# A change to a kernel

A Trainium2 kernel in raw Bass. Each change is traced through the code before it is run; then its result is given, and at the end why.

## The inputs

The reference program's inputs, by name, type and shape:

~~~text
x: float32 [3125, 64]
src: int32 [103125]
dst: int32 [103125]
edge_attr_64: float32 [103125, 64]
L0_gnn_enc_node_w: float32 [64, 64]
L0_gnn_enc_node_b: float32 [64]
L0_gnn_enc_edge_w: float32 [64, 64]
L0_gnn_enc_edge_b: float32 [64]
L0_gnn_ln_g: float32 [4, 64]
L0_gnn_ln_b: float32 [4, 64]
L0_gnn_mlp1_w: float32 [4, 64, 128]
L0_gnn_mlp1_b: float32 [4, 128]
L0_gnn_mlp_ln_g: float32 [4, 128]
L0_gnn_mlp_ln_b: float32 [4, 128]
L0_gnn_mlp2_w: float32 [4, 128, 64]
L0_gnn_mlp2_b: float32 [4, 64]
L0_gnn_t: float32 [4]
~~~

## The kernel

This version passes the check below. Parts that the changes do not touch are left out, as marked.

~~~python
import concourse.bass as bass
from concourse import mybir
from contextlib import ExitStack
P = 128
F = 64
HID = 128
LAYERS = 4
NODES = 3125
EDGES = 103125
NT = -(-NODES // P)
NP_ROWS = NT * P
HALVES = 2
CH = 1024
KT = CH // P
BANK = 512
SLOTS = 3
XS = 4
SQ = 32
NSQ = CH // SQ
FB = F // SQ
NSTORE = P // SQ
EA = -(-EDGES // HALVES)
EB = EDGES - EA
COLS = -(-EA // BANK) * BANK
NBLK = -(-COLS // CH)
TAIL = [512, 512, 256, 128, 128]
WIDTHS = [CH] * ((COLS - sum(TAIL)) // CH) + TAIL
STARTS = [sum(WIDTHS[:_c]) for _c in range(len(WIDTHS))]
NCH = len(WIDTHS)
ROWS = P // HALVES
RC = COLS // ROWS
SKIP = (COLS - EA) // P
BOUNDARY_ROW = NBLK * CH * HALVES
ZERO_ROW = BOUNDARY_ROW + 1
TABLE_ROWS = BOUNDARY_ROW + 2
EPS_MSG = 1e-7
LN_EPS = 1e-5
BIG = 1.5e38
FAR = 1 << 20
GROUPS = [(0, 3), (3, 4), (7, 4), (11, 4), (15, 4), (19, 4), (23, 2)]
NG = len(GROUPS)
TG = 4
H0_GROUPS = [(0, 7), (7, 7), (14, 7), (21, 4)]
KEY_SLOTS = 3
KEEP_CHUNKS = 2
KEEP_SLOTS = 2
NKEEP = -(-NCH // KEEP_CHUNKS)
GB = 5
PIECES_1H = NT // GB
SPLIT = 2
PARTS = [(0, SPLIT), (SPLIT, PIECES_1H)]
HOT_SLOTS = 2
BIT_SLOTS = 3
FIRST_CHOSEN = [c for c in range(NCH) if c % 2 == 0 and 4 <= c <= 48]
CHOSEN = [c for c in range(NCH) if c < 2 or (c % 2 == 0 or c % 8 == 5) and 4 <= c <= 48]
BUILD_SLOT = {0: 50, 1: 52}
BANKS = sorted(set(FIRST_CHOSEN + CHOSEN), key=lambda c: BUILD_SLOT.get(c, c))
BANK_SLOTS = [BUILD_SLOT.get(c, c) for c in BANKS]
NB1H = len(BANKS)
PART_SCALE = [2.0 ** 14, 2.0 ** 13, 2.0 ** 11, 2.0 ** 7, 2.0 ** -1]
BANK_COLS = HALVES * BANK
SUB = NB1H * BANK_COLS // P
assert ROWS * RC == COLS and sum(n for _, n in GROUPS) == NT and sum(n for _, n in H0_GROUPS) == NT
def width(c):
    return WIDTHS[c]
def tiles(c):
    return width(c) // P
def first_tile(c):
    return SKIP if c == 0 else 0
def chosen(layer):
    return FIRST_CHOSEN if layer == 0 else CHOSEN
def bank_of(c):
    return BANKS.index(c)
def bank_built_for(slot):
    return BANK_SLOTS.index(slot) if slot in BANK_SLOTS else None
def pieces_before(layer, c):
    past = len(FIRST_CHOSEN) + (layer - 1) * len(CHOSEN) if layer > 0 else 0
    return PIECES_1H * (past + sum(k < c for k in chosen(layer)))
def hot_slot(c):
    return CHOSEN.index(c) % HOT_SLOTS
def loads_before(layer, c):
    per_layer = sum(hot_slot(k) == hot_slot(c) for k in CHOSEN)
    return (layer - 1) * per_layer + CHOSEN.index(c) // HOT_SLOTS
def gathered_tiles(layer, c):
    return BANK // P if c in chosen(layer) else tiles(c)
def block_of(c):
    return STARTS[c] // CH, STARTS[c] % CH
def keep_chunks(b):
    return range(b * KEEP_CHUNKS, min((b + 1) * KEEP_CHUNKS, NCH))
GATHERS_UP_TO = []
for _g in range(LAYERS * NCH):
    _c = _g % NCH
    GATHERS_UP_TO.append((GATHERS_UP_TO[_g - SLOTS] if _g >= SLOTS else 0) + HALVES * (gathered_tiles(_g // NCH, _c) - first_tile(_c)))
assert sum(WIDTHS) == COLS and NCH % SLOTS == 0 and NCH % 2 == 0 and NT % GB == 0 and SUB * P == NB1H * BANK_COLS
assert all(tiles(c) == KT for c in BANKS) and min(BANK_SLOTS) >= 4 and SKIP < BANK // P
def gnn_kernel(nc, x_nodes, x_t, dst_stream, src_tiles, src_banks, attr_t, enc_node_w, enc_node_b, enc_edge_w, enc_edge_b,
               ln_g, ln_b, mlp1, mlp_ln_g, mlp_ln_b, mlp2_w, mlp2_b, t_in,
# ... lines 98 to 100 left out
    ALU, ACT, AX = mybir.AluOpType, mybir.ActivationFunctionType, mybir.AxisListType
# ... lines 102 to 104 left out
    z_rows = z_table.rearrange("(t p) f -> p t f", p=P)
    rows_by_chunk = rows_table[0:BOUNDARY_ROW, :].rearrange("(c b i h) (f e) -> c (h f) i b e", c=NBLK, i=SQ, h=HALVES, f=FB)
    with ExitStack() as ctx:
        def sb(name, shape, dt=f32):
            return ctx.enter_context(nc.sbuf_tensor(name, shape, dt))
        def slots(name, n, shape, dt=f32):
            return [sb(f"{name}{s}", shape, dt) for s in range(n)]
        def sem(name):
            return ctx.enter_context(nc.semaphore(name))
        def sems(name, n):
            return [sem(f"{name}{s}") for s in range(n)]
        ident = sb("ident", [P, P])
        ones = sb("ones", [P, P])
        eps_col = sb("eps_col", [P, 1])
        enc_edge2 = sb("enc_edge2", [P, P])
        edge_bias = sb("edge_bias", [P, 1])
        enc_node = sb("enc_node", [F + 1, F])
        w1 = sb("w1", [F + 1, LAYERS, HID])
        w2 = sb("w2", [HID, LAYERS, F])
        b2 = sb("b2", [P, LAYERS, F])
        w1_mean = sb("w1_mean", [F + 1, LAYERS])
        w2_mean = sb("w2_mean", [HID, LAYERS])
        b2_mean = sb("b2_mean", [P, LAYERS])
        g1c = sb("g1c", [HID, LAYERS])
        b1c = sb("b1c", [HID, LAYERS])
        lng = sb("lng", [P, LAYERS, F])
        lnb = sb("lnb", [P, LAYERS, F])
        tcol = sb("tcol", [P, LAYERS])
        keep8 = slots("keep", KEEP_SLOTS, [P, KEEP_CHUNKS * CH], u8)
        one_hot = sb("one_hot", [P, PIECES_1H, GB, BANK_COLS], fp8)
        z_parts = sb("z_parts", [P, NT, 3, F], bf16)
        scale_of = sb("scale_of", [P, NT])
        bit_value = sb("bit_value", [P, GB])
        lane_off = sb("lane_off", [P, 1])
        idx = sb("idx", [P, NBLK * KT * HALVES], i32)
        attr = slots("attr", SLOTS, [P, CH])
        gath = slots("gath", SLOTS, [P, KT * HALVES * F])
        msg = slots("msg", SLOTS, [P, CH])
        decay = slots("decay", SLOTS, [P, CH])
        top = slots("top", 2, [P, 1])
        state_all = sb("state_all", [P, 2, 2, CH])
        state = [state_all[:, s] for s in range(2)]
        rows_all = sb("rows_all", [P, 2, NSQ, 2, SQ])
        rows = [rows_all[:, s] for s in range(2)]
        below = state_all[:, :, :, :].rearrange("p a b c -> p (a b c)")[:, 0:NT * P].rearrange("p (t r) -> p t r", r=P)
# ... lines 150 to 160 left out
        BW = BANK_COLS // 4
        HOT_WORDS = PIECES_1H * GB * BANK_COLS // 4
        N_SHARED, N_AGG, N_BITS = 4 * TG * HID + 4 * TG * F, NT * 2 * F, (PIECES_1H + 1) * BW
# ... lines 164 to 166 left out
        hot = [one_hot, between[:, 0:HOT_WORDS].bitcast(fp8).rearrange("p (i k c) -> p i k c", i=PIECES_1H, k=GB)]
        def carve(at, n, inner):
            return shared[:, at:at + TG * inner * n].rearrange("p (s t e) -> p s t e", s=n, e=inner)
        hid_all, nb_all = carve(0, 2, HID), carve(4 * TG * HID, 2, F)
        hid, nb = [hid_all[:, s] for s in range(2)], [nb_all[:, s] for s in range(2)]
        hidT = [shared[:, (2 + s) * TG * HID:(3 + s) * TG * HID] for s in range(2)]
        z_rest = shared[:, 0:NT * F].rearrange("p (t f) -> p t f", f=F)
        bits_now = [shared[:, 0:N_BITS], between[:, N_SHARED + N_AGG:N_SHARED + N_AGG + N_BITS], sb("bits_third", [P, N_BITS])[:, :]]
        bits_words = [b.bitcast(i32) for b in bits_now]
        lane_bytes = [b[:, PIECES_1H * BW:(PIECES_1H + 1) * BW].bitcast(u8) for b in bits_now]
        lane_bits = [shared[:, (PIECES_1H + 1) * BW:(PIECES_1H + 1 + GB) * BW].bitcast(i32),
                     x_sb[:, :, :].rearrange("p t f -> p (t f)")[:, 0:GB * BW].bitcast(i32)]
        lane_miss = shared[:, (PIECES_1H + 1 + GB) * BW:(PIECES_1H + 2 + GB) * BW].bitcast(u8)
        node_in = slots("node_in", 2, [P, TG, F])
        inT = slots("inT", 2, [F + 1, TG * P])
        sq1 = [gath[1][:, s * TG * HID:(s + 1) * TG * HID].rearrange("p (t e) -> p t e", e=HID) for s in range(2)]
        sq2 = slots("sq2", 2, [P, TG, F])
        sq3 = [attr[2][:, s * TG * F:(s + 1) * TG * F].rearrange("p (t f) -> p t f", f=F) for s in range(2)]
        zn = slots("zn", 2, [P, TG, F])
        yn = [attr[s][:, 0:TG * F].rearrange("p (t f) -> p t f", f=F) for s in range(2)]
        var1, sd1, rstd1 = (slots(n, 2, [P, TG]) for n in ("var1", "sd1", "rstd1"))
        var2, sd2, rstd2 = (slots(n, 2, [P, TG]) for n in ("var2", "sd2", "rstd2"))
        var3, sd3, rstd3, mean3 = (slots(n, 2, [P, TG]) for n in ("var3", "sd3", "rstd3", "mean3"))
        agg_parts = agg.rearrange("p t (f q j) -> p t f q j", q=2, j=SQ)
        agg_flat = between[:, N_SHARED:N_SHARED + N_AGG]
        keys = agg_flat[:, 0:RC]
        key_rows = [agg_flat[:, (1 + i) % KEY_SLOTS * RC:((1 + i) % KEY_SLOTS + 1) * RC] for i in range(KEY_SLOTS)]
# ... lines 194 to 197 left out
        src_i, lane_i32, blk_i = (scratch[:, n * SUB:(n + 1) * SUB].bitcast(i32) for n in (0, 1, 2))
        blk, five, power = (scratch[:, n * SUB:(n + 1) * SUB] for n in (3, 4, 5))
        factor = scratch[:, 2 * SUB:3 * SUB]
        bits = scratch[:, 6 * SUB:6 * SUB + (PIECES_1H + 1) * SUB // 4].bitcast(u8).rearrange("p (r c) -> p r c", c=SUB)
# ... lines 202 to 222 left out
        X = [ctx.enter_context(nc.psum_tensor(f"X{s}", [P, CH], f32)) for s in range(XS)]
# ... lines 224 to 227 left out
        def ends_at(layer):
            return X[(layer + 1) * NCH % XS][0:1, :]
        h0_bank = [in_bank[0], in_bank[1], hid_bank[0], hid_bank[1]]
        settled = sem("settled")
        x_landed, dst_landed, consts_landed, consts_set = sem("x_landed"), sem("dst_landed"), sem("consts_landed"), sem("consts_set")
        params_landed, t_landed, idx_landed, nodes_landed = sem("params_landed"), sem("t_landed"), sem("idx_landed"), sem("nodes_landed")
        pool_set, ident_set, zero_stored = sem("pool_set"), sem("ident_set"), sem("zero_stored")
        keep_ready, keep_stored, keep_landed = sem("keep_ready"), sem("keep_stored"), sems("keep_landed", KEEP_SLOTS)
        banks_landed, bits_steps, bits_ready, bits_stored = sem("banks_landed"), sem("bits_steps"), sem("bits_ready"), sem("bits_stored")
        bits_landed, off_lane, spread, built = sems("bits_landed", BIT_SLOTS), sem("off_lane"), sem("spread"), sem("built")
        used, hot_stored, hot_landed = sem("used"), sems("hot_stored", len(PARTS)), [sems(f"hot_landed{s}_", len(PARTS)) for s in range(HOT_SLOTS)]
        split_steps, z_split, attr_used = sem("split_steps"), sem("z_split"), sem("attr_used")
        keys_stored, prep = sem("keys_stored"), sem("prep")
        diag_ready, bounds_ready, h0_ready, h0_copied = sem("diag_ready"), sem("bounds_ready"), sem("h0_ready"), sem("h0_copied")
        rows_found, keys_gathered = sem("rows_found"), sems("keys_gathered", KEY_SLOTS)
        keys_counted, counted_under, pos_ready = sem("keys_counted"), sem("counted_under"), sem("pos_ready")
        centred, weights_ready = sem("centred"), sem("weights_ready")
        z_shifted, z_ready, z_stored = sem("z_shifted"), sem("z_ready"), sem("z_stored")
        attr_landed, gathered, stored = sems("attr_landed", SLOTS), sems("gathered", SLOTS), sems("stored", 2)
        x_ready, msg_ready, tm_ready, pen_ready = sem("x_ready"), sem("msg_ready"), sem("tm_ready"), sem("pen_ready")
        first_max, run_max, last_max, shifted = sem("first_max"), sem("run_max"), sem("last_max"), sem("shifted")
        above_ready, exp_ready, below_ready, decay_ready = sem("above_ready"), sem("exp_ready"), sem("below_ready"), sem("decay_ready")
        weighted, den_ready, num_ready = sem("weighted"), sem("den_ready"), sem("num_ready")
        den_turned, rows_ready = sem("den_turned"), sem("rows_ready")
        ends_t, ends_shifted, ends_exped, ends_step = sem("ends_t"), sem("ends_shifted"), sem("ends_exped"), sem("ends_step")
        ends_ready, ends_stored = sem("ends_ready"), sem("ends_stored")
        agg_gathered = sems("agg_gathered", NG)
        nb_ready = sem("nb_ready")
        node_step, in_ready, in_t, in_copied = sem("node_step"), sem("in_ready"), sem("in_t"), sem("in_copied")
# ... lines 257 to 262 left out
        N_X, N_DST, N_CONST, N_PARAM = 3, 6, 3, 7
        PREP_CHUNKS = range(1, 1 + NT)
        @block.sync
        def _(sp):
            sp.dma_start(enc_node[0:F, :], enc_node_w).then_inc(x_landed, 16)
            sp.dma_start(enc_node[F:F + 1, :], enc_node_b).then_inc(x_landed, 16)
            sp.dma_start(xT[0:F, :], x_t).then_inc(x_landed, 16)
            for h in range(HALVES):
                sp.dma_start(dnow[h * ROWS:(h + 1) * ROWS, :], dst_now[h]).then_inc(dst_landed, 16)
                sp.dma_start(dbef[h * ROWS:(h + 1) * ROWS, :], dst_before[h]).then_inc(dst_landed, 16)
                sp.dma_start(last_i[:, h:h + 1], dst_stream[h:h + 1, COLS:COLS + 1].broadcast_to([P, 1])).then_inc(dst_landed, 16)
            sp.dma_start(idx[:, :], src_tiles).then_inc(idx_landed, 16)
            sp.wait_ge(consts_set, 1)
            for h in range(HALVES):
                sp.dma_start(enc_edge2[h * F:(h + 1) * F, h * F:(h + 1) * F], enc_edge_w).then_inc(consts_landed, 16)
            sp.dma_start(edge_bias[:, :], enc_edge_b).then_inc(consts_landed, 16)
            def load_attr(g):
                if g >= SLOTS:
                    sp.wait_ge(attr_used, g - SLOTS + 1)
                c = g % NCH
                blk, at = block_of(c)
                sp.dma_start(attr[g % SLOTS][:, 0:width(c)], attr_t[blk * P:(blk + 1) * P, at:at + width(c)])\
                    .then_inc(attr_landed[g % SLOTS], 16)
            def load_keep(k):
                layer, b = k // NKEEP, k % NKEEP
                if k >= KEEP_SLOTS:
                    layer_was, b_was = (k - KEEP_SLOTS) // NKEEP, (k - KEEP_SLOTS) % NKEEP
                    sp.wait_ge(pen_ready, layer_was * NCH + keep_chunks(b_was)[-1] + 1)
                at = STARTS[keep_chunks(b)[0]]
                n = sum(width(c) for c in keep_chunks(b))
                for h in range(HALVES):
                    sp.dma_start(keep8[k % KEEP_SLOTS][h * F:(h + 1) * F, 0:n],
                                 keep_stream[h][:, at:at + n].broadcast_to([F, n])).then_inc(keep_landed[k % KEEP_SLOTS], 16)
            def store_rows(layer, c, parts):
                g = layer * NCH + c
                blk, at = block_of(c)
                b0 = at // SQ
                n = NSQ - b0 if layer == 0 and c == NCH - 1 else width(c) // SQ
                sp.wait_ge(rows_ready, g + 1)
                for a in parts:
                    sp.dma_start(rows_by_chunk[blk, a, :, b0:b0 + n, :],
                                 rows[g % 2][a * SQ:(a + 1) * SQ, 0:n].rearrange("i b q j -> i b (q j)")).then_inc(stored[g % 2], 16)
            def load_bits(n):
                if n == 0:
                    sp.wait_ge(bits_stored, 16)
                    sp.wait_ge(z_split, 1)
                if n >= BIT_SLOTS:
                    sp.wait_ge(built, (n - BIT_SLOTS + 1) * PIECES_1H)
                sp.dma_start(bits_now[n % BIT_SLOTS].bitcast(u8).rearrange("p (r c) -> p r c", c=BANK_COLS),
                             bits_dram[:, n * BANK_COLS:(n + 1) * BANK_COLS].unsqueeze(0)
                             .broadcast_to([P, PIECES_1H + 1, BANK_COLS])).then_inc(bits_landed[n % BIT_SLOTS], 16)
            def store_part(n, part):
                a, b = PARTS[part]
                sp.wait_ge(built, n * PIECES_1H + b)
                sp.dma_start(one_hot_dram[n * P:(n + 1) * P, a:b], one_hot[:, a:b]).then_inc(hot_stored[part], 16)
            load_attr(0)
            sp.wait_ge(consts_set, 4)
            sp.wait_ge(keep_ready, 1)
            for h in range(HALVES):
                sp.dma_start(keep_stream[h][:, 0:COLS].rearrange("o (r c) -> (o r) c", c=RC),
                             keepc[h * ROWS:(h + 1) * ROWS, :]).then_inc(keep_stored, 16)
            for i, (t, n) in enumerate(H0_GROUPS):
                sp.wait_ge(h0_copied, i + 1)
                sp.dma_start(z_rows[:, t:t + n, :], z_sb[:, t:t + n, :]).then_inc(z_stored, 16)
            sp.wait_ge(keep_stored, 16 * HALVES)
            load_keep(0)
            sp.dma_start(tcol[:, :], t_in.broadcast_to([P, LAYERS])).then_inc(t_landed, 16)
            sp.wait_ge(keep_ready, 2)
            sp.dma_start(keys_dram, keys).then_inc(keys_stored, 16)
            load_attr(1)
            load_attr(2)
            for k in range(1, KEEP_SLOTS):
                load_keep(k)
            sp.wait_ge(rows_found, 1)
            sp.dma_start(src_i, src_banks).then_inc(banks_landed, 16)
            sp.wait_ge(bits_ready, 1)
            sp.dma_start(bits_dram.rearrange("r (q c) -> q r c", c=SUB), bits).then_inc(bits_stored, 16)
            load_bits(0)
            for n in range(1, BIT_SLOTS):
                load_bits(n)
            sp.dma_start(w1[:, :, :], mlp1).then_inc(params_landed, 16)
            sp.dma_start(w2[:, :, :], mlp2_w).then_inc(params_landed, 16)
            sp.dma_start(b2[:, :, :], mlp2_b.broadcast_to([P, LAYERS, F])).then_inc(params_landed, 16)
            sp.dma_start(g1c[:, :], mlp_ln_g).then_inc(params_landed, 16)
            sp.dma_start(b1c[:, :], mlp_ln_b).then_inc(params_landed, 16)
            sp.dma_start(lng[:, :, :], ln_g.broadcast_to([P, LAYERS, F])).then_inc(params_landed, 16)
            sp.dma_start(lnb[:, :, :], ln_b.broadcast_to([P, LAYERS, F])).then_inc(params_landed, 16)
            sp.dma_start(rows_table[ZERO_ROW:ZERO_ROW + 1, :], zero_row[:, :]).then_inc(zero_stored, 16)
            loaded = 3
            for layer in range(LAYERS):
                for c in range(NCH):
                    g = layer * NCH + c
                    if c % KEEP_CHUNKS == 0 and c < NCH - KEEP_CHUNKS and layer * NKEEP + c // KEEP_CHUNKS >= 1:
                        load_keep(layer * NKEEP + c // KEEP_CHUNKS + KEEP_SLOTS - 1)
                    while loaded <= min(g + SLOTS + 2, (layer + 1) * NCH + SLOTS - 1, LAYERS * NCH - 1):
                        load_attr(loaded)
                        loaded += 1
                    if layer == 0:
                        for part in (1, 0):
                            n = bank_built_for(c + 2 + (part == 0))
                            if n is not None:
                                store_part(n, part)
                        n = bank_built_for(c + 2)
                        if n is not None and n + BIT_SLOTS < NB1H:
                            load_bits(n + BIT_SLOTS)
                    if layer == LAYERS - 1 and c == 0:
                        sp.wait_ge(built, NB1H * PIECES_1H)
                        sp.dma_start(x_sb[:, :, :], x_nodes).then_inc(nodes_landed, 16)
                    store_rows(layer, c, range(NSTORE if c < NCH - 1 else NSTORE // 2))
                sp.wait_ge(ends_ready, layer + 1)
                sp.dma_start(rows_table[BOUNDARY_ROW:BOUNDARY_ROW + 1, :],
# ... lines 374 to 389 left out
        def _(pool):
# ... lines 391 to 398 left out
            def settle():
                pool.sem_inc(settled, 1)
            def gather_keys(i):
                if i == 0:
                    pool.wait_ge(rows_found, 1)
                    pool.wait_ge(keys_stored, 16)
                if i >= KEY_SLOTS:
                    pool.wait_ge(keys_counted, i - KEY_SLOTS + 1)
                settle()
                pool.indirect_dma_start(out=key_rows[i % KEY_SLOTS], out_offset=None, in_=keys_dram,
                                        in_offset=bass.IndirectOffsetOnAxis(ap=row_i[:, i:i + 1], axis=0))\
                    .then_inc(keys_gathered[i % KEY_SLOTS], 16)
            for layer in range(LAYERS):
# ... lines 412 to 416 left out
                for c in range(NCH):
                    g = layer * NCH + c
                    s = g % SLOTS
                    if g >= SLOTS:
                        pool.wait_ge(x_ready, g - SLOTS + 1)
                    settle()
                    for n in range(first_tile(c) * HALVES, gathered_tiles(layer, c) * HALVES):
                        col = STARTS[c] // P * HALVES + n
                        pool.indirect_dma_start(out=gath[s][:, n * F:(n + 1) * F], out_offset=None, in_=z_table,
                                                in_offset=bass.IndirectOffsetOnAxis(ap=idx[:, col:col + 1], axis=0))\
                            .then_inc(gathered[s], 16)
                    if layer == 0 and c in PREP_CHUNKS:
                        gather_keys(c - PREP_CHUNKS[0])
                pool.wait_ge(stored[0], 16 * NSTORE * ((layer + 1) * NCH // 2 + ((layer + 1) * NCH) % 2))
                pool.wait_ge(stored[1], 16 * NSTORE * ((layer + 1) * NCH // 2))
                pool.wait_ge(ends_stored, 16 * (layer + 1))
                if layer == 0:
# ... lines 434 to 442 left out
        def _(pe):
            pe.wait_ge(x_landed, 16 * N_X)
            pe.wait_ge(consts_set, 3)
            for i, (t0, n) in enumerate(H0_GROUPS):
                for t in range(t0, t0 + n):
                    last = nc.tensor.matmul(h0_bank[i][:, (t - t0) * F:(t - t0 + 1) * F], xT[:, t * P:(t + 1) * P],
                                            enc_node[:, :], start=True, stop=True)
                last.then_inc(h0_ready, 1)
            pe.wait_ge(diag_ready, 1)
            nc.tensor.matmul(conv_bank[0][:, 0:P], ones[:, :], diag[:, :], start=True, stop=True).then_inc(bounds_ready, 1)
            pe.wait_ge(consts_landed, 16 * N_CONST)
            pe.wait_ge(pool_set, 2)
            pe.wait_ge(h0_copied, len(H0_GROUPS))
            def edge_product(layer, c):
                g = layer * NCH + c
                s = g % SLOTS
                pe.wait_ge(attr_landed[s], 16 * (g // SLOTS + 1))
                if g >= XS:
                    pe.wait_ge(num_ready, g - XS + 1)
                for b in range(0, width(c), BANK):
                    last = nc.tensor.matmul(X[g % XS][:, b:b + BANK], enc_edge2[:, :], attr[s][:, b:b + BANK],
                                            start=True, stop=False)
                last.then_inc(attr_used, 1)
            def add_by_one_hot(layer, c, part):
                x = X[(layer * NCH + c) % XS]
                if part == 0 and c == chosen(layer)[0]:
                    pe.wait_ge(z_split, layer + 1)
                if layer == 0:
                    bank = one_hot
                else:
                    bank = hot[hot_slot(c)]
                    pe.wait_ge(hot_landed[hot_slot(c)][part], 16 * (loads_before(layer, c) + 1))
                for i in range(*PARTS[part]):
                    if layer == 0:
                        pe.wait_ge(built, bank_of(c) * PIECES_1H + i + 1)
                    for k in range(GB):
                        for third in range(3):
                            for h in range(HALVES):
                                last = nc.tensor.matmul(x[h * F:(h + 1) * F, BANK:CH], z_parts[:, i * GB + k, third, :],
                                                        bank[:, i, k, h * BANK:(h + 1) * BANK], start=False,
                                                        stop=(i * GB + k == NT - 1 and third == 2))
                    last.then_inc(used, 1)
            def add_rows(layer, c):
                g = layer * NCH + c
                s = g % SLOTS
                pe.wait_ge(gathered[s], 16 * GATHERS_UP_TO[g])
                for k in range(gathered_tiles(layer, c)):
                    last = nc.tensor.matmul(X[g % XS][:, k * P:(k + 1) * P], gath[s][:, k * P:(k + 1) * P], ident[:, :],
                                            is_transpose=True, start=False,
                                            stop=((k + 1) * P % BANK == 0 or k + 1 == tiles(c)))
                last.then_inc(x_ready, 1)
            def turn_z(q, i, n):
                if q >= 2:
                    pe.wait_ge(in_copied, q - 1)
                for k in range(n):
                    nc.tensor.matmul(in_bank[q % 2][0:F, k * P:(k + 1) * P], z_sb[:, GROUPS[i][0] + k, :], ident[:, :],
                                     is_transpose=True, start=k == 0, stop=False)
            def turn_in(q, n):
                pe.wait_ge(in_ready, q + 1)
                for k in range(n):
                    last = nc.tensor.matmul(in_bank[q % 2][0:F, k * P:(k + 1) * P], node_in[q % 2][:, k, :], ident[:, :],
                                            is_transpose=True, start=False, stop=k == n - 1)
                last.then_inc(in_t, 1)
            def hidden(q, i, n, layer):
                pe.wait_ge(in_copied, q + 1)
                for k in range(n):
                    last = nc.tensor.matmul(hid_bank[q % 2][:, k * HID:(k + 1) * HID], inT[q % 2][:, k * P:(k + 1) * P],
                                            w1[:, layer, :], start=True, stop=True)
                last.then_inc(hidden_ready, 1)
            def turn_hid(q, i, n):
                pe.wait_ge(hid_ready, q + 1)
                for k in range(n):
                    last = nc.tensor.transpose(turn_bank[q % 2][:, k * P:(k + 1) * P], hid[q % 2][:, k, :], ident[:, :])
                last.then_inc(hid_t, 1)
            def convolve(q, i, n, layer):
                pe.wait_ge(hid_copied, q + 1)
                for k in range(n):
                    last = nc.tensor.matmul(conv_bank[q % 2][:, k * F:(k + 1) * F], hidT[q % 2][:, k * P:(k + 1) * P],
                                            w2[:, layer, :], start=True, stop=True)
                last.then_inc(conv_ready, 1)
            for layer in range(LAYERS):
                if layer > 0:
                    pe.wait_ge(h_added, layer * NG)
                edge_product(layer, 0)
                edge_product(layer, 1)
# ... lines 528 to 543 left out
                w = width(NCH - 1)
                pe.wait_ge(last_max, g + 1)
                pe.wait_ge(num_ready, g - XS + 2)
                nc.tensor.matmul(ends_at(layer)[:, 0:P], top[g % 2][:, :], ident[:, :], start=True, stop=True).then_inc(ends_t, 1)
                pe.wait_ge(num_ready, g + 1)
                for n in range(2):
                    last = nc.tensor.matmul(ends_at(layer)[:, (n + 1) * P:(n + 2) * P], state[g % 2][:, n, w - 1:w], ident[:, :],
                                            start=True, stop=True)
                last.then_inc(ends_t, 1)
                pe.wait_ge(ends_ready, layer + 1)
                if layer == 0:
                    pe.wait_ge(weights_ready, 1)
                turn_z(layer * NG, 0, GROUPS[0][1])
                for i in range(NG + 1):
# ... lines 558 to 569 left out
        def _(act):
            def penalties(layer, c):
                g = layer * NCH + c
                s = g % SLOTS
                w = width(c)
                k, at = layer * NKEEP + c // KEEP_CHUNKS, STARTS[c] - STARTS[c - c % KEEP_CHUNKS]
                act.wait_ge(keep_landed[k % KEEP_SLOTS], 16 * HALVES * (k // KEEP_SLOTS + 1))
                if g >= SLOTS:
                    act.wait_ge(num_ready, g - SLOTS + 1)
                nc.scalar.activation(decay[s][:, 0:w], keep8[k % KEEP_SLOTS][:, at:at + w], ACT.Copy,
                                     scale=BIG, bias=-BIG).then_inc(pen_ready, 1)
            def messages(layer, c):
                g = layer * NCH + c
                s = g % SLOTS
                w = width(c)
                act.wait_ge(x_ready, g + 1)
                if g >= SLOTS:
                    act.wait_ge(weighted, g - SLOTS + 1)
                nc.scalar.activation(msg[s][:, 0:w], X[g % XS][:, 0:w], ACT.Relu, bias=edge_bias[:, :]).then_inc(msg_ready, 1)
                act.wait_ge(msg_ready, g + 1)
                nc.scalar.activation(X[g % XS][:, 0:w], msg[s][:, 0:w], ACT.Copy, scale=tcol[:, layer:layer + 1])\
                    .then_inc(tm_ready, 1)
# ... lines 592 to 604 left out
            def spread_lanes(n, ks):
                if ks[0] == 0:
                    act.wait_ge(bits_landed[n % BIT_SLOTS], 16 * (n // BIT_SLOTS + 1))
                    if n > 0:
                        act.wait_ge(spread, GB * n)
                    nc.scalar.activation(lane_miss, lane_bytes[n % BIT_SLOTS], ACT.Abs, bias=lane_off[:, :]).then_inc(off_lane, 1)
                    act.wait_ge(off_lane, n + 1)
                    if n > 1:
                        act.wait_ge(built, (n - 1) * PIECES_1H)
                for k in ks:
                    nc.scalar.activation(lane_bits[n % 2][:, k * BW:(k + 1) * BW].bitcast(u8), lane_miss, ACT.Relu,
                                         bias=bit_value[:, k:k + 1], scale=-float(4 << k)).then_inc(spread, 1)
            def count_keys(i):
                if i == 0:
                    act.wait_ge(rows_found, 1)
                act.wait_ge(keys_gathered[i % KEY_SLOTS], 16 * (i // KEY_SLOTS + 1))
                if i > 0:
                    act.wait_ge(keys_counted, i)
                nc.scalar.activation(junk[:, :], key_rows[i % KEY_SLOTS], ACT.Sign, scale=-1.0, bias=query_under[:, i:i + 1],
                                     accum_out=cnt_eq[:, i:i + 1]).then_inc(counted_under, 1)
                act.wait_ge(counted_under, i + 1)
                nc.scalar.activation(junk[:, :], key_rows[i % KEY_SLOTS], ACT.Sign, scale=-1.0, bias=query_over[:, i:i + 1],
                                     accum_out=cnt_le[:, i:i + 1]).then_inc(keys_counted, 1)
# ... lines 628 to 640 left out
            def denominators(layer, i):
                t, n = GROUPS[i]
                act.wait_ge(agg_gathered[i], 16 * n * (layer + 1))
                nc.scalar.activation(nb[(layer * NG + i) % 2][:, 0:n, :].rearrange("p t (f j) -> p t f j", f=FB),
                                     agg_parts[:, t:t + n, :, 0, :], ACT.Copy, bias=1e-16)\
                    .then_inc(nb_ready, 1)
            def copy_in(q, n):
                act.wait_ge(in_t, q + 1)
                nc.scalar.activation(inT[q % 2][0:F, 0:n * P], in_bank[q % 2][0:F, 0:n * P], ACT.Copy).then_inc(in_copied, 1)
            def square_hidden(q, n):
                act.wait_ge(hidden_ready, q + 1)
                for k in range(n):
                    last = nc.scalar.activation(sq1[q % 2][:, k, :], hid_bank[q % 2][:, k * HID:(k + 1) * HID], ACT.Square,
                                                accum_out=var1[q % 2][:, k:k + 1])
                last.then_inc(var1_ready, 1)
            def square_h(q, t, n):
                act.wait_ge(h_added, q + 1)
                for k in range(n):
                    last = nc.scalar.activation(sq2[q % 2][:, k, :], h_sb[:, t + k, :], ACT.Square, accum_out=var2[q % 2][:, k:k + 1])
                last.then_inc(var2_ready, 1)
            def deviation(count, ready, var, sd, n, scale, done):
                act.wait_ge(ready, count)
                nc.scalar.activation(sd[:, 0:n], var[:, 0:n], ACT.Sqrt, bias=eps_col[:, :], scale=scale).then_inc(done, 1)
            def copy_hid(q, n, layer):
                act.wait_ge(hid_t, q + 1)
                nc.scalar.activation(hidT[q % 2][:, 0:n * P], turn_bank[q % 2][:, 0:n * P], ACT.Relu,
                                     bias=b1c[:, layer:layer + 1], scale=g1c[:, layer:layer + 1]).then_inc(hid_copied, 1)
            def clip_z(q, t, n):
                act.wait_ge(z_shifted, q + 1)
                nc.scalar.activation(z_sb[:, t:t + n, :], zn[q % 2][:, 0:n, :], ACT.Relu).then_inc(z_ready, 1)
            def square_y(i, n):
                act.wait_ge(y_ready, i + 1)
                for k in range(n):
                    last = nc.scalar.activation(sq3[i % 2][:, k, :], yn[i % 2][:, k, :], ACT.Square, accum_out=var3[i % 2][:, k:k + 1])
                last.then_inc(var3_ready, 1)
            def write_out(i, t, n):
                act.wait_ge(rstd3_ready, i + 1)
                for k in range(n):
                    last = nc.scalar.activation(x_sb[:, t + k, :], yn[i % 2][:, k, :], ACT.Copy, scale=rstd3[i % 2][:, k:k + 1])
                last.then_inc(fin_ready, 1)
            for i, (t, n) in enumerate(H0_GROUPS):
                act.wait_ge(h0_ready, i + 1)
                nc.scalar.activation(z_sb[:, t:t + n, :], h0_bank[i][:, 0:n * F].rearrange("p (t f) -> p t f", f=F), ACT.Copy)\
                    .then_inc(h0_copied, 1)
            act.wait_ge(consts_landed, 16 * N_CONST)
            act.wait_ge(consts_set, 5)
            for layer in range(LAYERS):
# ... lines 688 to 725 left out
                for a in range(NSTORE // 2, NSTORE):
                    act.dma_start(rows_by_chunk[blk, a, :, b0:b0 + n, :],
                                  rows[g % 2][a * SQ:(a + 1) * SQ, 0:n].rearrange("i b q j -> i b (q j)")).then_inc(stored[g % 2], 16)
                nc.scalar.activation(sd3[0][:, 0:1], eps_col[:, :], ACT.Sqrt)
                if layer == 0:
# ... lines 731 to 758 left out
        def _(dve):
            v = nc.vector
            class Steps:
                def __init__(self, s, n=0):
                    self.s, self.n = s, n
                def mark(self, ins):
                    self.n += 1
                    ins.then_inc(self.s, 1)
                def wait(self):
                    dve.wait_ge(self.s, self.n)
                def link(self, ins):
                    self.mark(ins)
                    self.wait()
            v.memset(enc_edge2[:, :], 0.0).then_inc(consts_set, 1)
            v.memset(ones[:, :], 1.0).then_inc(consts_set, 1)
            v.memset(xT[F:F + 1, :], 1.0).then_inc(consts_set, 1)
# ... lines 775 to 812 left out
            p.link(v.tensor_scalar(row_f[:, :], row_f[:, :], float(ROWS - 1), None, ALU.add))
            v.tensor_copy(row_i[:, :], row_f[:, :]).then_inc(rows_found, 1)
            def turn_state(layer, c, q, done):
                g = layer * NCH + c
                w = width(c)
                v.transpose(rows[g % 2][:, 0:w // SQ, q, :], state[g % 2][:, q, 0:w].rearrange("p (b j) -> p b j", j=SQ))\
                    .then_inc(done, 1)
# ... lines 820 to 849 left out
            def numerator_sums(layer, c):
# ... lines 851 to 853 left out
                if g >= 2:
                    dve.wait_ge(stored[g % 2], 16 * NSTORE * (g // 2))
                turn_state(layer, c, 0, den_turned)
                dve.wait_ge(weighted, g + 1)
# ... lines 858 to 865 left out
            def softmax_sums(layer, c):
                running_max(layer, c)
                if c == NCH - 1:
                    ends_maxima(layer)
                if c > 0:
                    numerator_sums(layer, c - 1)
                denominator_sums(layer, c)
                if c == NCH - 1:
                    numerator_sums(layer, c)
            def split_z(layer):
                if layer == 0:
                    dve.wait_ge(h0_copied, len(H0_GROUPS))
                    dve.wait_ge(prep, p.n)
                else:
                    dve.wait_ge(z_ready, layer * NG)
                d = Steps(split_steps, layer * 4)
                d.link(v.tensor_tensor(z_rest, z_sb[:, :, :], scale_of[:, :].unsqueeze(2).broadcast_to([P, NT, F]), ALU.mult))
                d.link(v.tensor_copy(z_parts[:, :, 0, :], z_rest))
                d.link(v.tensor_tensor(z_rest, z_rest, z_parts[:, :, 0, :], ALU.subtract))
                d.link(v.tensor_copy(z_parts[:, :, 1, :], z_rest))
                v.tensor_tensor(z_parts[:, :, 2, :], z_rest, z_parts[:, :, 1, :], ALU.subtract).then_inc(z_split, 1)
# ... lines 887 to 922 left out
            def find_positions():
                dve.wait_ge(keys_counted, NT)
                dve.wait_ge(rows_found, 1)
                p.link(v.tensor_tensor(cnt_eq[:, :], cnt_le[:, :], cnt_eq[:, :], ALU.subtract))
                p.mark(v.tensor_scalar(cnt_eq[:, :], cnt_eq[:, :], 1.0, None, ALU.min))
# ... lines 928 to 959 left out
            def ends_maxima(layer):
                at = ends_at(layer)
                dve.wait_ge(ends_t, 2 * layer + 1)
                ns.mark(v.tensor_copy(ends[:, 0:F], at[:, 0:F]))
                ns.link(v.tensor_scalar(ends[:, F:P], at[:, F:P], pen_same[0:1, :], None, ALU.add))
                ns.link(v.tensor_tensor(ends_max[:, :], ends[:, 0:F], ends[:, F:P], ALU.max))
                ns.mark(v.tensor_tensor(ends_shift[:, 0:F], ends[:, 0:F], ends_max[:, :], ALU.subtract))
                v.tensor_tensor(ends_shift[:, F:P], ends[:, F:P], ends_max[:, :], ALU.subtract).then_inc(ends_shifted, 1)
            def merge_ends(layer):
                at = ends_at(layer)
                dve.wait_ge(ends_t, 2 * layer + 2)
                dve.wait_ge(ends_exped, layer + 1)
                ns.mark(v.tensor_tensor(ends_w[:, 0, :], at[:, P:2 * P], ends_exp[:, :], ALU.mult))
                ns.link(v.tensor_tensor(ends_w[:, 1, :], at[:, 2 * P:3 * P], ends_exp[:, :], ALU.mult))
                v.tensor_tensor(ends_row[:, :, :, :].rearrange("o f q j -> o q f j"),
                                ends_w[:, :, 0:F].rearrange("o q (f j) -> o q f j", f=FB),
                                ends_w[:, :, F:P].rearrange("o q (f j) -> o q f j", f=FB), ALU.add).then_inc(ends_ready, 1)
            def root(count, ready, sd, rstd, n):
                dve.wait_ge(ready, count)
                ns.link(v.reciprocal(rstd[:, 0:n], sd[:, 0:n]))
            def scaled(dst, src, rstd, n, size):
                return v.tensor_tensor(dst, src, rstd[:, 0:n].unsqueeze(2).broadcast_to([P, n, size]), ALU.mult)
# ... lines 982 to 1057 left out
def kernel(x, src, dst, edge_attr_64, L0_gnn_enc_node_w, L0_gnn_enc_node_b, L0_gnn_enc_edge_w, L0_gnn_enc_edge_b,
# ... lines 1059 to 1063 left out
    def arr(a):
        return np.asarray(a)
    x, src, dst, attr = arr(x), arr(src), arr(dst), arr(edge_attr_64)
    x_pad = np.zeros((NP_ROWS, F), x.dtype)
    x_pad[:NODES] = x
    def streams(a, front):
        s = np.zeros((HALVES, front + COLS) + a.shape[1:], a.dtype)
        s[0, front + COLS - EA:] = a[:EA]
        s[1, front + COLS - EB:] = a[EA:][::-1]
        return s
    def chunked(a):
        s = np.zeros((HALVES, NBLK * CH) + a.shape[2:], a.dtype)
        s[:, :COLS] = a
        return s.reshape((HALVES, NBLK) + ((CH,) if a.ndim > 2 else (KT, P)) + a.shape[2:])
    dst_s = streams(dst, 1)
    dst_s[0, :1 + COLS - EA] = -1
    dst_s[1, :1 + COLS - EB] = FAR
    dst_s[0, 0], dst_s[1, 0] = -2, 2 * FAR
    src_s = chunked(streams(src, 0)).transpose(3, 1, 2, 0).reshape(P, NBLK * KT * HALVES)
    src_b = np.stack([streams(src, 0)[:, c * CH + BANK:(c + 1) * CH] for c in BANKS]).reshape(P, SUB)
    attr_s = chunked(streams(attr, 0)).transpose(1, 0, 3, 2).reshape(NBLK * P, CH)
    nxt = list(range(1, LAYERS)) + [0]
    mlp1 = np.concatenate([arr(L0_gnn_mlp1_w), arr(L0_gnn_mlp1_b)[:, None, :]], axis=1)
    arrays = {
        "x_nodes": x_pad.reshape(NT, P, F).transpose(1, 0, 2),
        "x_t": x_pad.T,
        "dst_stream": dst_s,
        "src_tiles": src_s,
        "src_banks": src_b,
        "attr_t": attr_s,
        "enc_node_w": arr(L0_gnn_enc_node_w),
        "enc_node_b": arr(L0_gnn_enc_node_b).reshape(1, F),
        "enc_edge_w": arr(L0_gnn_enc_edge_w),
        "enc_edge_b": np.concatenate([arr(L0_gnn_enc_edge_b)] * HALVES).reshape(P, 1),
        "ln_g": arr(L0_gnn_ln_g)[nxt].reshape(1, LAYERS, F),
        "ln_b": arr(L0_gnn_ln_b)[nxt].reshape(1, LAYERS, F),
        "mlp1": mlp1.transpose(1, 0, 2),
# ... lines 1101 to 1108 left out
    args = [nc.dram_tensor(k, a.shape, mybir.dt.from_np(a.dtype), kind="ExternalInput").ap() for k, a in arrays.items()]
    f32 = mybir.dt.float32
    args.append(nc.dram_tensor("z_table", (NP_ROWS, F), f32).ap())
    args.append(nc.dram_tensor("rows_table", (TABLE_ROWS, 2 * F), f32).ap())
    args.append(nc.dram_tensor("keep_dram", (HALVES, COLS), mybir.dt.uint8).ap())
    args.append(nc.dram_tensor("keys_dram", (P, RC), f32).ap())
    args.append(nc.dram_tensor("bits_dram", (PIECES_1H + 1, NB1H * BANK_COLS), mybir.dt.uint8).ap())
    args.append(nc.dram_tensor("one_hot_dram", (NB1H * P, PIECES_1H, GB, BANK_COLS), mybir.dt.float8e5).ap())
    args.append(nc.dram_tensor("y_out", (NODES, F), f32, kind="ExternalOutput").ap())
# ... lines 1118 to 1121 left out
~~~

## The check

Each version is built for the chip and then run in the instruction-level simulator with its race detector on. The run must end, and the outputs must be finite and agree with the reference within bounds. A version can fail by a data race, a semaphore race, a deadlock, NaN or inf, wrong values, a read of memory that it has not written, or a refusal by the build. The simulator fills memory that was never written with NaN and refuses most reads of bytes that still belong to an earlier tile. The race detector takes semaphore waits and drains, with what follows from them, as order. Queue order serves between TensorE's matmuls and transposes, except in the row-tile case below; on another engine it does not order a compute instruction's write after an earlier compute instruction's read, whatever the distance. It also counts as data races, when nothing orders them, two engines on one PSUM bank and 32-partition quadrant, reads included; two matmuls from different row tiles of one tiling mode into one bank and quadrant; and two Pool instructions in which different Q7 cores both read or both write the same 16 partitions, the cores being counted from each operand's start partition. A wait on an engine's compute instruction covers its earlier compute instructions. Most reads of SBUF or PSUM bytes last written under another tensor's name are refused, padding included.

## Change 1, to the kernel above

~~~diff
--- before.py
+++ after.py
@@ -50,8 +50,10 @@
 SPLIT = 2
 PARTS = [(0, SPLIT), (SPLIT, PIECES_1H)]
 HOT_SLOTS = 2
+PAIR_SLOTS = 2
+PAIRS = NCH // 2
 BIT_SLOTS = 3
-FIRST_CHOSEN = [c for c in range(NCH) if c % 2 == 0 and 4 <= c <= 48]
+FIRST_CHOSEN = [c for c in range(NCH) if (c % 2 == 0 or c % 8 == 5) and 4 <= c <= 48]
 CHOSEN = [c for c in range(NCH) if c < 2 or (c % 2 == 0 or c % 8 == 5) and 4 <= c <= 48]
 BUILD_SLOT = {0: 50, 1: 52}
 BANKS = sorted(set(FIRST_CHOSEN + CHOSEN), key=lambda c: BUILD_SLOT.get(c, c))
@@ -85,6 +87,12 @@
     return BANK // P if c in chosen(layer) else tiles(c)
 def block_of(c):
     return STARTS[c] // CH, STARTS[c] % CH
+def attr_cols(c):
+    return HALVES * min(width(c), BANK)
+def attr_at(c):
+    return attr_cols(c - 1) if c % 2 else 0
+def attr_parts(c):
+    return P if width(c) == CH else F
 def keep_chunks(b):
     return range(b * KEEP_CHUNKS, min((b + 1) * KEEP_CHUNKS, NCH))
 GATHERS_UP_TO = []
@@ -116,7 +124,7 @@
         ident = sb("ident", [P, P])
         ones = sb("ones", [P, P])
         eps_col = sb("eps_col", [P, 1])
-        enc_edge2 = sb("enc_edge2", [P, P])
+        enc_edge2 = sb("enc_edge2", [P, F])
         edge_bias = sb("edge_bias", [P, 1])
         enc_node = sb("enc_node", [F + 1, F])
         w1 = sb("w1", [F + 1, LAYERS, HID])
@@ -137,7 +145,7 @@
         bit_value = sb("bit_value", [P, GB])
         lane_off = sb("lane_off", [P, 1])
         idx = sb("idx", [P, NBLK * KT * HALVES], i32)
-        attr = slots("attr", SLOTS, [P, CH])
+        attr = slots("attr", PAIR_SLOTS, [P, 2 * CH])
         gath = slots("gath", SLOTS, [P, KT * HALVES * F])
         msg = slots("msg", SLOTS, [P, CH])
         decay = slots("decay", SLOTS, [P, CH])
@@ -181,7 +189,7 @@
         inT = slots("inT", 2, [F + 1, TG * P])
         sq1 = [gath[1][:, s * TG * HID:(s + 1) * TG * HID].rearrange("p (t e) -> p t e", e=HID) for s in range(2)]
         sq2 = slots("sq2", 2, [P, TG, F])
-        sq3 = [attr[2][:, s * TG * F:(s + 1) * TG * F].rearrange("p (t f) -> p t f", f=F) for s in range(2)]
+        sq3 = [attr[s][:, CH:CH + TG * F].rearrange("p (t f) -> p t f", f=F) for s in range(2)]
         zn = slots("zn", 2, [P, TG, F])
         yn = [attr[s][:, 0:TG * F].rearrange("p (t f) -> p t f", f=F) for s in range(2)]
         var1, sd1, rstd1 = (slots(n, 2, [P, TG]) for n in ("var1", "sd1", "rstd1"))
@@ -243,7 +251,7 @@
         keys_counted, counted_under, pos_ready = sem("keys_counted"), sem("counted_under"), sem("pos_ready")
         centred, weights_ready = sem("centred"), sem("weights_ready")
         z_shifted, z_ready, z_stored = sem("z_shifted"), sem("z_ready"), sem("z_stored")
-        attr_landed, gathered, stored = sems("attr_landed", SLOTS), sems("gathered", SLOTS), sems("stored", 2)
+        attr_landed, gathered, stored = sems("attr_landed", PAIR_SLOTS), sems("gathered", SLOTS), sems("stored", 2)
         x_ready, msg_ready, tm_ready, pen_ready = sem("x_ready"), sem("msg_ready"), sem("tm_ready"), sem("pen_ready")
         first_max, run_max, last_max, shifted = sem("first_max"), sem("run_max"), sem("last_max"), sem("shifted")
         above_ready, exp_ready, below_ready, decay_ready = sem("above_ready"), sem("exp_ready"), sem("below_ready"), sem("decay_ready")
@@ -274,15 +282,15 @@
             sp.dma_start(idx[:, :], src_tiles).then_inc(idx_landed, 16)
             sp.wait_ge(consts_set, 1)
             for h in range(HALVES):
-                sp.dma_start(enc_edge2[h * F:(h + 1) * F, h * F:(h + 1) * F], enc_edge_w).then_inc(consts_landed, 16)
+                sp.dma_start(enc_edge2[h * F:(h + 1) * F, :], enc_edge_w).then_inc(consts_landed, 16)
             sp.dma_start(edge_bias[:, :], enc_edge_b).then_inc(consts_landed, 16)
-            def load_attr(g):
-                if g >= SLOTS:
-                    sp.wait_ge(attr_used, g - SLOTS + 1)
-                c = g % NCH
-                blk, at = block_of(c)
-                sp.dma_start(attr[g % SLOTS][:, 0:width(c)], attr_t[blk * P:(blk + 1) * P, at:at + width(c)])\
-                    .then_inc(attr_landed[g % SLOTS], 16)
+            def load_attr_pair(k):
+                if k >= PAIR_SLOTS:
+                    sp.wait_ge(attr_used, 2 * (k - PAIR_SLOTS + 1))
+                c = k % PAIRS * 2
+                parts, n = attr_parts(c), attr_at(c + 1) + attr_cols(c + 1)
+                sp.dma_start(attr[k % PAIR_SLOTS][0:parts, 0:n], attr_t[k % PAIRS * P:k % PAIRS * P + parts, 0:n])\
+                    .then_inc(attr_landed[k % PAIR_SLOTS], 16)
             def load_keep(k):
                 layer, b = k // NKEEP, k % NKEEP
                 if k >= KEEP_SLOTS:
@@ -315,7 +323,7 @@
                 a, b = PARTS[part]
                 sp.wait_ge(built, n * PIECES_1H + b)
                 sp.dma_start(one_hot_dram[n * P:(n + 1) * P, a:b], one_hot[:, a:b]).then_inc(hot_stored[part], 16)
-            load_attr(0)
+            load_attr_pair(0)
             sp.wait_ge(consts_set, 4)
             sp.wait_ge(keep_ready, 1)
             for h in range(HALVES):
@@ -329,8 +337,7 @@
             sp.dma_start(tcol[:, :], t_in.broadcast_to([P, LAYERS])).then_inc(t_landed, 16)
             sp.wait_ge(keep_ready, 2)
             sp.dma_start(keys_dram, keys).then_inc(keys_stored, 16)
-            load_attr(1)
-            load_attr(2)
+            load_attr_pair(1)
             for k in range(1, KEEP_SLOTS):
                 load_keep(k)
             sp.wait_ge(rows_found, 1)
@@ -348,14 +355,16 @@
             sp.dma_start(lng[:, :, :], ln_g.broadcast_to([P, LAYERS, F])).then_inc(params_landed, 16)
             sp.dma_start(lnb[:, :, :], ln_b.broadcast_to([P, LAYERS, F])).then_inc(params_landed, 16)
             sp.dma_start(rows_table[ZERO_ROW:ZERO_ROW + 1, :], zero_row[:, :]).then_inc(zero_stored, 16)
-            loaded = 3
+            loaded = PAIR_SLOTS
             for layer in range(LAYERS):
                 for c in range(NCH):
                     g = layer * NCH + c
-                    if c % KEEP_CHUNKS == 0 and c < NCH - KEEP_CHUNKS and layer * NKEEP + c // KEEP_CHUNKS >= 1:
-                        load_keep(layer * NKEEP + c // KEEP_CHUNKS + KEEP_SLOTS - 1)
-                    while loaded <= min(g + SLOTS + 2, (layer + 1) * NCH + SLOTS - 1, LAYERS * NCH - 1):
-                        load_attr(loaded)
+                    if c == 0 and layer > 0:
+                        load_keep(layer * NKEEP + KEEP_SLOTS - 1)
+                    if (c + 1) % KEEP_CHUNKS == 0 and c + 1 < NCH - KEEP_CHUNKS:
+                        load_keep(layer * NKEEP + (c + 1) // KEEP_CHUNKS + KEEP_SLOTS - 1)
+                    while loaded <= min((g + 5) // 2, (layer + 1) * PAIRS + PAIR_SLOTS - 1, LAYERS * PAIRS - 1):
+                        load_attr_pair(loaded)
                         loaded += 1
                     if layer == 0:
                         for part in (1, 0):
@@ -455,13 +464,16 @@
             pe.wait_ge(h0_copied, len(H0_GROUPS))
             def edge_product(layer, c):
                 g = layer * NCH + c
-                s = g % SLOTS
-                pe.wait_ge(attr_landed[s], 16 * (g // SLOTS + 1))
+                k = g // 2
+                s, at = k % PAIR_SLOTS, attr_at(c)
+                pe.wait_ge(attr_landed[s], 16 * (k // PAIR_SLOTS + 1))
                 if g >= XS:
                     pe.wait_ge(num_ready, g - XS + 1)
-                for b in range(0, width(c), BANK):
-                    last = nc.tensor.matmul(X[g % XS][:, b:b + BANK], enc_edge2[:, :], attr[s][:, b:b + BANK],
-                                            start=True, stop=False)
+                w = min(width(c), BANK)
+                for b in range(-(-width(c) // BANK)):
+                    for h in range(HALVES):
+                        last = nc.tensor.matmul(X[g % XS][h * F:(h + 1) * F, b * BANK:b * BANK + w], enc_edge2[b * F:(b + 1) * F, :],
+                                                attr[s][b * F:(b + 1) * F, at + h * w:at + (h + 1) * w], start=True, stop=False)
                 last.then_inc(attr_used, 1)
             def add_by_one_hot(layer, c, part):
                 x = X[(layer * NCH + c) % XS]
@@ -1081,7 +1093,14 @@
     dst_s[0, 0], dst_s[1, 0] = -2, 2 * FAR
     src_s = chunked(streams(src, 0)).transpose(3, 1, 2, 0).reshape(P, NBLK * KT * HALVES)
     src_b = np.stack([streams(src, 0)[:, c * CH + BANK:(c + 1) * CH] for c in BANKS]).reshape(P, SUB)
-    attr_s = chunked(streams(attr, 0)).transpose(1, 0, 3, 2).reshape(NBLK * P, CH)
+    attr_h = streams(attr, 0)
+    attr_s = np.zeros((PAIRS * P, 2 * CH), attr.dtype)
+    for c in range(NCH):
+        row, at, w = c // 2 * P, attr_at(c), min(width(c), BANK)
+        for b in range(attr_parts(c) // F):
+            for h in range(HALVES):
+                attr_s[row + b * F:row + (b + 1) * F, at + h * w:at + (h + 1) * w] = \
+                    attr_h[h, STARTS[c] + b * BANK:STARTS[c] + b * BANK + w].T
     nxt = list(range(1, LAYERS)) + [0]
     mlp1 = np.concatenate([arr(L0_gnn_mlp1_w), arr(L0_gnn_mlp1_b)[:, None, :]], axis=1)
     arrays = {
~~~

### Trace

1. Hunks in order.
 - Constants: PAIR_SLOTS=2, PAIRS=NCH//2. FIRST_CHOSEN gains the `c % 8 == 5` chunks.
 - New helpers `attr_cols`, `attr_at`, `attr_parts`.
 - `enc_edge2` becomes [P, F]. `attr` goes from three [P, CH] tiles to two [P, 2*CH]. `sq3` moves to columns CH and up of `attr[s]`.
 - `attr_landed` has two semaphores.
 - Weight DMAs fill both partition halves. `load_attr_pair` replaces `load_attr`.
 - Start-up loads pairs 0 and 1. The layer loop gets a new pair bound, and `load_keep` moves to odd c.
 - `edge_product` becomes K=64, M=64 matmuls.
 - The host packs `attr_s` by pair.

2. Constants by hand. EA=51563 and COLS=101*512=51712. The tail sums to 1536, so there are 49 chunks of 1024, then 512, 512, 256, 128, 128. NCH=54 and PAIRS=27, an exact pairing. CHOSEN has the 23 even chunks, six of `c % 8 == 5` (5, 13, 21, 29, 37, 45), and 0 and 1, which makes 31. BANKS was already that union, so NB1H=31 and the bank, DRAM and host bank shapes stay put.

3. Does the packing agree with the load and the matmul?
 - First pair (0,1): `attr_cols` 1024 each, `attr_at(1)`=1024, n=2048, parts 128.
 - Pair (48,49): 1024 + 1024 columns, parts 128. Chunk 49 fills only rows 0:64 and the rest are host zeros, never multiplied because `range(-(-512 // 512))` is one trip.
 - Pair (50,51): 1024 then 512, n=1536, parts 64. Pair (52,53): at=256, n=512, parts 64.
 - The host writes half h at `at + h * w`, rows `b * F`, from `STARTS[c] + b * BANK`. The matmul reads `attr[s][b * F:(b + 1) * F, at + h * w:...]` into rows h*F, columns b*512.
 That is the same product as the block-diagonal weight gave. Every read byte is covered by the pair's DMA.

4. Weights. Both DMAs write `enc_edge2[h * F:(h + 1) * F, :]` after `consts_set` 1, and PE waits `consts_landed` 48, which is two plus the bias. The memset precedes them. Closed.

5. Are the new matmuls legal? Stationary and moving operands both start at partition b*64 and the output starts at h*64. The Trainium skill's tensor-engine page asks the tile position to follow those starts at 0/32/64/96, which holds. N is at most 512 fp32, one bank.

6. Do row tiles collide in PSUM? X tiles are 4 KiB, two banks each. Row tile 0 (b=0) writes the first bank only, and row tile 64 (b=1) the second only. This holds in every reuse of X[g % 4], since no other printed matmul has K of 64 or less: h0 has K=65, hidden K=65, the rest K=128. Within a bank, h=0 and h=1 take different quadrants. The later K=128 transposes and one-hot products are another tiling mode, so the rule about row tiles of one mode is not met.

7. Does `start=True` twice in one bank clear the other half's bits? The Trainium skill's PSUM page puts the clear at bank × written quadrants. M=64 at partition 0 clears quadrants 0-1, and at 64 clears 2-3. Neither erases the other. For a 128-wide chunk only columns 0:128 are written and read. Later `start=False` adds land on set bits.

8. Attribute buffering. Pair k waits `attr_used >= 2*(k-1)`. Pair 2 waits 2 (chunks 0, 1, both in slot 0), pair 3 waits 4, pair 28 waits 54. `last.then_inc(attr_used, 1)` fires once per chunk, and a wait on the last matmul covers the earlier ones. PE waits `attr_landed[s] >= 16*(k // 2 + 1)`. The next load on that semaphore is issued only after PE consumed the former, so no foreign increment can meet the wait.

9. Can SP stall on the new pair schedule? At g=3 it reaches pair 4, waiting 6. At g=5, pair 5, waiting 8, which is `edge_product(7)`. The old bound at g=5 loaded up to 10 and waited 8 as well; even g now waits one less. `edge_product(7)` needs `num_ready` 4, that is chunk 3, whose rows buffer needs the store of chunk 1, already issued. At g=51 pair 28 waits 54, as load 56 did. The next layer gets pairs 27 and 28 ahead, both for its chunks 0 to 3. The layer tops up from there.

10. Keep loads. Layer 0: odd c=1..49 gives k=2..26. Later layers add k=layer*27+1 at c=0. The set equals the old one. The first k of a later layer must come from lines left out, as before. At odd c, k-2 covers chunks c-1 and c, so SP waits `pen_ready` c+1 before `store_rows(c)`. Could that wait on SP itself? `penalties(c)` needs `num_ready` c-2 (chunk c-3), and that needs stores of chunk c-5, already issued. Attributes through chunk c+4 were requested by c-1. Its keep slot was loaded two pairs earlier. ACT's exact order is left out, but no printed dependency leads back to SP's iteration c.

11. New layer-0 banks. Bank 5 was already built at slot 5 and stored; now PE reads it too. Can bank 6 overwrite it too early? `build_part` is partly left out; `pieces_before(0, c)` counts from `chosen(layer)`, so the printed count follows the new list: 5 for c=5, 10 for c=6. Can the extra use create a cycle? Bank 4, used, followed at once by bank 5 was already a one-slot distance under the same single `one_hot`; 5 followed by 6 is that pattern shifted by one. PE waits `built` at `bank_of(5)*5+i+1`, with bank_of(5)=1. Stores go 5.0 at SP c=2, 5.1 at c=3, 6.0 at c=3, so build 6.0 finds 5.0's store issued earlier.

12. Gather counts. `gathered_tiles(0, 5)` is now 4. Pool's loop and `GATHERS_UP_TO` both call it, so the `gathered` counts agree. `add_rows` reads four tiles of `gath`, all gathered; the second X bank comes from the one-hot product. `stop` on k=3 matches 512. The wait on `z_split` stays on `chosen(0)[0]`=4.

13. `sq3` and `yn`. `yn[s]` takes columns 0:256 and `sq3[s]` takes 1024:1280 of `attr[s]`: disjoint, same tensor name. Printed code reads `yn` and writes `sq3` behind `y_ready`, in the final output path. No load follows pair 107, and PE's last attribute reads precede `x_ready` of chunk 215, on which the later sums depend. The DVE and ACT ordering around them is by semaphores that did not change. Any alias of `attr` in the omitted definitions cannot be judged.

14. Space. `attr` goes from 12288 to 16384 bytes per partition and `enc_edge2` gives back 256, so growth is 3840 bytes. The definitions of `between`, `scratch`, `h_sb` and others are left out, so the total cannot be formed. A tight budget remains an open possibility.

15. Weighing. The riskiest new access is the pair of 64-row tiles writing X. It is closed by `b * BANK` in the output slice tying each row tile to its own bank, with `h * F` separating quadrants. The attribute refill is closed by `2 * (k - PAIR_SLOTS + 1)`. Remaining doubts are the unseen build waits for consecutive layer-0 banks, and SBUF space. No printed line leads to a failure, so a pass is forecast.

Verdict before the run: it passes the check (chance of passing: 77 in 100).

### Result

The version failed with a data race.

~~~text
PsumBankConflict: PSUM bank conflict (core 0): PE WRITE(X3) and the earlier DVE READ(X3) both use PSUM bank 6, partitions 0-31, and nothing orders them: the earlier instruction is DVE instruction #35 and engine PE is only synchronized with DVE instructions through #23.
Prior Instruction I-36585 : DVE TensorTensor wait:S[bounds_ready]>=1 out=[dt.float32@state_all_set:[[4096, 128], [1, 3200]]] in=[dt.float32@X3_set:[[1024, 128], [0, 25], [1, 128]], dt.float32@query_set:[[25, 128], [1, 25], [0, 128]]] op=AluOpType.is_le  update:S[prep]++1
Current Instruction I-9654 :  PE Matmult wait:S[attr_landed1]>=16 out=[dt.float32@X3_set:[[1024, 64], [1, 512]]] in=[dt.float32@attr1_set+1024:[[2048, 64], [1, 512]], dt.float32@enc_edge2_set:[[64, 64], [1, 64]]] start_tensor_calc=True stop_tensor_calc=False tile_size=(64, 64) tile_position=(0, 0) 
~~~

## Trying a fix

The message sets a PE matmul of the edge product, reading `attr1` from column 1024 into X3, against DVE instruction #35, which reads X3 against `query` into `state_all` after `bounds_ready`. The two share bank 6, partitions 0-31, and PE is synchronized with DVE only through #23. Pair 1 holds chunks 2 and 3, `attr_at(3)` is 1024 and 3 % XS is 3, so this is chunk 3's first use of X3. With g below XS, no `num_ready` wait covers it. Formerly `load_attr(3)` stood in SP's loop, behind `sp.wait_ge(rows_found, 1)`, so its landing carried DVE's search to PE. The change's `load_attr_pair(1)` also brings chunk 3, ahead of that wait. A repair must order the product after the search. A wait on PE states this directly and leaves chunk 2 and the pair load where they are.

~~~diff
--- before.py
+++ after.py
@@ -466,4 +466,6 @@
                 g = layer * NCH + c
                 k = g // 2
+                if g == XS - 1:
+                    pe.wait_ge(rows_found, 1)
                 s, at = k % PAIR_SLOTS, attr_at(c)
                 pe.wait_ge(attr_landed[s], 16 * (k // PAIR_SLOTS + 1))
~~~

`rows_found` rises on the conversion to `row_i`, which follows the X3 comparison on DVE, so the wait covers #35 and chunk 3 may then write X3. PE has issued the bounds product long before, and the old load order needed the same signal, so a cycle is unlikely. No count or space changes. What remains is a fault hidden behind this one: unseen build code for banks 5 and 6, or another order that late attribute loads supplied. Chance of passing: 77 in 100.

The patched version passed the check.

The run confirms that `pe.wait_ge(rows_found, 1)` at g=3 suffices for the check; the patched version was not run on a chip. The patch cures the fault, since PE itself now waits for the search. That `rows_found` rises after the X3 read rests on DVE lines left out, and the clean run bears it out. It gives up any overlap of chunk 3's product with the steps between the X3 read and `row_i`. Issuing `load_attr_pair(1)` after SP's wait on `rows_found` is another place, though it would hold back chunk 2 too.

## Why change 1 failed

The deciding rule is the check's: two engines on one PSUM bank and quadrant must be ordered, reads included. Before the change, SP's wait on `rows_found`, passed on through the landing of chunk 3's attributes, ordered DVE's read of X3 before PE's write.

The Trainium skill's PSUM page agrees, reporting `PSUM_COLLISION` and wrong reads for overlapping accesses. A matmul that came first would also replace the bounds. A chip is exposed whenever the schedule lets PE run ahead.

The trace in hindsight. No step judged the start-up hunk; step 1 only noted "Start-up loads pairs 0 and 1". Step 8 tested reuse of the `attr` slots and step 9 tested stalls. Neither asked what else the old loads ordered.

Step 6 counted X tiles as 4 KiB, two banks each, but did not multiply: four of them are 16 KiB, all of PSUM per partition, so `conv_bank[0]` must lie inside an X tile. The exact alias and the `is_le` are in lines left out, but the printed lines already show set-up work in PSUM and a load moved ahead of SP's wait.

Step 15's "No printed line leads to a failure" was therefore too strong. Its claim that the 64-row tiles writing X are closed held only for those tiles against each other. The sums in steps 2, 9, 10 and 14 hold. The build waits and the SBUF space that steps 11, 14 and 15 left in doubt gave no failure in the run of the patched version.

To carry over. When a change moves a DMA ahead of a wait on its issuing queue, list every consumer that inherited that wait through the DMA's semaphore, including first writes to PSUM tiles that set-up work still reads under another name.
